# A change to a kernel

A Trainium2 kernel in raw Bass. Each change is traced through the code before it is run; then its result is given, and at the end why.

## The inputs

The reference program's inputs, by name, type and shape:

~~~text
L0_attn_x: float32 [16, 256, 128]
L0_attn_W_qkv: float32 [128, 384]
L0_attn_ln_gamma: float32 [8]
L0_attn_ln_beta: float32 [8]
L0_attn_W_proj: float32 [128, 128]
L0_attn_b_proj: float32 [128]
L0_ffn_Win: float32 [128, 64]
L0_ffn_bin_: float32 [64]
L0_ffn_W1: float32 [64, 16]
L0_ffn_b1: float32 [64, 16]
L0_ffn_W2: float32 [64, 16]
L0_ffn_b2: float32 [64]
L0_ffn_Wout: float32 [64, 128]
L0_ffn_bout: float32 [128]
L1_attn_Wq: float32 [128, 128]
L1_attn_bq: float32 [128]
L1_attn_Wk: float32 [128, 128]
L1_attn_bk: float32 [128]
L1_attn_Wv: float32 [128, 128]
L1_attn_bv: float32 [128]
L1_attn_Wo: float32 [128, 128]
L1_attn_bo: float32 [128]
L1_ffn_gamma: float32 [128]
L1_ffn_beta: float32 [128]
L1_ffn_w_q: float32 [2048, 128]
L1_ffn_keys: float32 [8, 32, 2, 128]
L1_ffn_key_in: float32 [1024, 128]
L1_ffn_key_out: float32 [1024, 128]
~~~

## The kernel

This version passes the check below. Parts that the changes do not touch are left out, as marked.

~~~python
import concourse.bass as bass
from concourse import mybir
from contextlib import ExitStack
import numpy as np
P = 128
D = 128
BATCH, SEQ = 16, 256
T = BATCH * SEQ
NT = T // P
HEADS, HD = 16, 8
WIN = 64
GT = 4
# ... lines 13 to 25 left out
PAIRS = HEADS // 2
def build(nc, A, out):
    fp32 = mybir.dt.float32
    ALU = mybir.AluOpType
    ACT = mybir.ActivationFunctionType
    X = mybir.AxisListType.X
    ctx = ExitStack()
    with ctx:
        def sb(name, shape):
            return ctx.enter_context(nc.sbuf_tensor(name, shape, fp32))
        def sem(name):
            return ctx.enter_context(nc.semaphore(name))
        def sems(stage, names):
            return {n: sem(f"{stage}_{n}") for n in names.split()}
        x_sb = sb("x_sb", [P, NT, D])
        xT = sb("xT", [P, T])
        ident = sb("ident", [P, P])
        hmask = sb("hmask", [P, HEADS])
        vmask = sb("vmask", [P, 2])
        headsel = sb("headsel", [P, 8, P])
        stats = sb("stats", [P, NT, 6])
        mdiff = sb("mdiff", [P, NT])
        negmean = sb("negmean", [P, NT])
        vareps = sb("vareps", [P, NT])
        stdev = sb("stdev", [P, NT])
        rstd = sb("rstd", [P, NT])
        xn = sb("xn", [P, 2, GT, D])
        win2 = sb("win2", [P, 2, M_FF])
        bin2 = sb("bin2", [P, 1])
        w1c = sb("w1c", [P, NJ])
        b1c = sb("b1c", [P, NJ])
        b1e = sb("b1e", [P, NJ])
        w2c = sb("w2c", [P, NJ])
        b2c = sb("b2c", [M_FF, 1])
        b2r = sb("b2r", [M_FF, P])
        wout2 = sb("wout2", [P, D])
        w2o = sb("w2o", [P, JPE, D])
        bout_bc = sb("bout_bc", [P, D])
        ffn_add = sb("ffn_add", [P, D])
        wqkv = sb("wqkv", [P, 3 * D])
        wproj = sb("wproj", [P, D])
# ... lines 67 to 74 stand in the diff
        bkc = sb("bkc", [P, 1])
        bq_bc = sb("bq_bc", [P, D])
        upper = sb("upper", [P, P])
        slots = sb("slots", [P, SLOTS])
        bv_bc = sb("bv_bc", [P, D])
        bo_bc = sb("bo_bc", [P, D])
        weff = sb("weff", [P, 2 * PH * NK])
        weffk = sb("weffk", [P, 2 * NK * PH])
        kinT = sb("kinT", [P, NCH, 4, NK])
        kout = sb("kout", [P, NCH, D])
        rowsD = sb("rowsD", [P, 2, 4, NE])
        pg = sb("pg", [P, 1])
        pb_ = sb("pb_", [P, 1])
        work = sb("work", [P, 26000])
        def cut(at, *shape):
            n = int(np.prod(shape))
            v = work[:, at:at + n]
            if len(shape) == 2:
                v = v.rearrange("p (a b) -> p a b", b=shape[1])
            if len(shape) == 3:
                v = v.rearrange("p (a b c) -> p a b c", b=shape[1], c=shape[2])
            if len(shape) == 4:
                v = v.rearrange("p (a b c d) -> p a b c d", b=shape[1], c=shape[2], d=shape[3])
            return v, at + n
        bank = [ctx.enter_context(nc.psum_tensor(f"bank{i}", [P, 512], fp32)) for i in range(8)]
        s_x = sem("s_x")
        s_id = sem("s_id")
        s_wf = sem("s_wf")
        s_w = sem("s_w")
        s_out = sem("s_out")
        s_go = sem("s_go")
        s_set = sem("s_set")
        s_setp = sem("s_setp")
# ... lines 108 to 114 stand in the diff
                        "tok o g cg y x dz")
        pk_dm = [sem("pk_dm0"), sem("pk_dm1")]
        last_x = {0: (s_x, 16 * NG)}
        last_x[1] = (ff["x"], 2 + NG)
        last_x[2] = (L0["x"], NP_)
        last_x[3] = (ff["x"], 2 + 2 * NG)
        last_x[4] = (pk["x"], 1 + NT)
        last_x[5] = (L1["x"], 1 + NP_)
        last_x[6] = (pk["x"], 1 + 2 * NT)
        h_ff, o = cut(0, 2, NJ, GW)
        hsum, _ = cut(o, 2, GW)
        xs0, o = cut(0, 2, 2 * P)
        qc0, o = cut(o, 512)
        sq0, o = cut(o, 512)
# ... lines 129 to 135 stand in the diff
        on0, o = cut(o, 2, P)
        oT0, o = cut(o, 2 * P)
        sum0, o = cut(o, 64)
        var0, o = cut(o, 64)
        sd0, o = cut(o, 64)
        rs0, o = cut(o, 64)
        mx0, o = cut(o, 4, 8)
        rec0, o = cut(o, 2, 16)
        assert o <= 20000, o
        sq1, o = cut(0, 2, SEQ)
        n2, o = cut(o, 2, SEQ)
        n2w, o = cut(o, 2, SEQ)
        m8, o = cut(o, 2, 8)
        selT, o = cut(o, 2, SEQ)
        sel, o = cut(o, 2, 2, P)
        rk, o = cut(o, 2, BATCH * HEADS)
        ones, o = cut(o, P)
        xs1, o = cut(o, SEQ)
        S1, o = cut(o, 2, 2, HEADS * SLOTS)
        Qn, o = cut(o, 2, P)
        QM1, o = cut(o, HEADS * SLOTS)
        kT1, o = cut(o, SEQ)
        Vs1, o = cut(o, 4, HEADS, HD + 1)
        E1, o = cut(o, PAIRS, SEQ)
        PT1, o = cut(o, PAIRS, 2, P)
        ST1, o = cut(o, PAIRS, SEQ)
        OSTEP = 48
        O1, o = cut(o, PAIRS, OSTEP)
        oT1, o = cut(o, 2, P)
        mx1, o = cut(o, PAIRS)
        rec1, o = cut(o, PAIRS, 2)
        assert o <= 26000, o
        NPAIR = NT // 2
        bnst, o = cut(0, 8, 6)
        bnmv, o = cut(o, 2)
        bnve, o = cut(o, 1)
        bnsd, o = cut(o, 1)
        bnrs, o = cut(o, 1)
        bna, o = cut(o, 1)
        bnb, o = cut(o, 1)
# ... lines 176 to 216 left out
        def _(sp):
# ... lines 218 to 225 left out
            for r in range(2):
                half = slice(r * M_FF, (r + 1) * M_FF)
# ... lines 228 to 237 left out
                load(dst[:, :], A[name].rearrange("(o d) -> o d", o=1).to_broadcast([P, D]))
            load(hmask[:, :], A["c_hmask"])
            load(upper[:, :], A["c_upper"])
            load(slots[:, :], A["c_slots"].rearrange("(o d) -> o d", o=1).to_broadcast([P, SLOTS]))
            load(vmask[:, :], A["c_vmask"])
            load(headsel[:, :, :], A["c_headsel"])
            load(wqkv[:, :], A["L0_attn_W_qkv"])
            load(wproj[:, :], A["L0_attn_W_proj"])
            for dst, name in ((gcol, "L0_attn_ln_gamma"), (bcol, "L0_attn_ln_beta")):
                load(dst[:, :], A[name].rearrange("(o d e) -> o d e", o=1, e=1).to_broadcast([HEADS, HD, 1]))
            for i, name in enumerate(("Wq", "Wk", "Wv", "Wo")):
                load(w1nat[:, i, :], A[f"L1_attn_{name}"])
            load(bqc[:, :], A["L1_attn_bq"].rearrange("(m o) -> m o", o=1))
            load(bkc[:, :], A["L1_attn_bk"].rearrange("(m o) -> m o", o=1))
            load(pg[:, :], A["L1_ffn_gamma"].rearrange("(m o) -> m o", o=1))
            load(pb_[:, :], A["L1_ffn_beta"].rearrange("(m o) -> m o", o=1))
            load(keysn, A["L1_ffn_keys"].rearrange("h k p d -> (h k p) d").rearrange("(c q) d -> q c d", q=P))
            load(wqn, A["L1_ffn_w_q"].rearrange("(c q) d -> q c d", q=P))
            load(kinn, A["L1_ffn_key_in"].rearrange("(c q) d -> q c d", q=P))
            for c in range(4):
                load(kout[c * NK:(c + 1) * NK, :, :],
                     A["L1_ffn_key_out"].rearrange("(i c j) d -> c i j d", c=4, j=NCH)[c])
            for n in range(2 * NT):
                sp.wait_ge(pk["T"], 2 * n + 1)
                for c in range(4):
                    r = slice(c * NK, (c + 1) * NK)
                    sp.dma_start(rowsD[r, n % 2, c, :], rowsT[r, n % 2, 1, :]).then_inc(pk_dm[n % 2], 16)
            ov = out.rearrange("b (c p) d -> p (b c) d", p=P)
            sp.wait_ge(*last_x[STAGES])
            for g in range(4):
                sp.dma_start(ov[:, g * 8:(g + 1) * 8, :], x_sb[:, g * 8:(g + 1) * 8, :]).then_inc(s_out, 16)
            sp.wait_ge(s_out, 64)
        @block.gpsimd
        def _(pool):
            def add_row(row, done):
                with pool.Fori(0, NG) as g:
                    xg = x_sb[:, bass.ds(g * GT, GT), :]
                    nc.gpsimd.tensor_tensor(xg, xg, row[:, :].unsqueeze(1).to_broadcast([P, GT, D]),
                                            ALU.add).then_inc(done, 1)
            def head_keys_0(s):
# ... lines 278 to 286 stand in the diff
                        pool.wait_ge(s["v"], u - 1)
                    nc.gpsimd.tensor_copy(xs0[:, par, :], xT[:, bass.ds(u * SEQ, SEQ)]).then_inc(s["xs"], 1)
                slot(0, 0)
                slot(1, 1)
                pair(0, 0)
                slot(2, 0)
                with pool.Fori(0, NP_ // 2 - 2) as i:
                    pair(2 * i + 1, 1)
                    slot(2 * i + 3, 1)
                    pair(2 * i + 2, 0)
                    slot(2 * i + 4, 0)
                pair(NP_ - 3, 1)
                slot(NP_ - 1, 1)
                pair(NP_ - 2, 0)
                pair(NP_ - 1, 1)
            def values(s):
                nc.gpsimd.tensor_copy(xs1, xT[:, 0:SEQ]).then_inc(s["xs"], 1)
                with pool.Fori(1, NP_) as b:
                    pool.wait_ge(s["qv"], b)
                    nc.gpsimd.tensor_copy(xs1, xT[:, bass.ds(b * SEQ, SEQ)]).then_inc(s["xs"], 1)
            def product_keys(s, f):
                pool.wait_ge(s["bsc"], 2 * f + 2)
                def pair(p):
                    nc.gpsimd.tensor_copy(xs5, xT[:, bass.ds(p * 2 * P, 2 * P)]).then_inc(s["xs"], 1)
                    pool.wait_ge(s["xs"], f * NPAIR + p + 1)
                    pool.sem_inc(s_go, 1)
                    nc.gpsimd.tensor_scalar(zT.rearrange("p (a c t) -> p a t c", a=2, c=4),
                                            xs5.rearrange("p (a t c) -> p a t c", a=2, c=4), bna[:, 0:1], bnb[:, 0:1], ALU.mult, ALU.add).then_inc(s["zt"], 1)
                pair(0)
                with pool.Fori(1, NPAIR) as p:
                    pool.wait_ge(s["o"], 4 * (f * NPAIR + p))
                    pool.wait_ge(s["sim"], 2 * (f * NPAIR + p))
                    pool.sem_inc(s_go, 1)
                    pair(p)
            nc.gpsimd.memset(rowsD[:, :, :, :], 0.0).then_inc(pk["dz"], 1)
            for k in range(STAGES):
                s = pr
                pool.wait_ge(s["tr"], 2 + (k + 1) * NG)
                if k == 0 or k == 2:
                    pool.wait_ge(s_set, SET_FFN)
                    add_row(ffn_add, ff["cb"])
                if k == 1:
                    pool.wait_ge(s_w, 16 * NW)
                    add_row(bproj_bc, L0["cb"])
                    pool.wait_ge(s["ev"], 2 + (k + 1) * NG)
                    head_keys_0(L0)
                if k == 4:
                    add_row(bo_bc, L1["cb"])
                    pool.wait_ge(s["ev"], 2 + (k + 1) * NG)
                    values(L1)
                if k == 3 or k == 5:
                    pool.wait_ge(pr["ev"], 2 + (k + 1) * NG)
                    product_keys(pk, (k - 3) // 2)
        @block.vector
        def _(dve):
            dve.sem_inc(pk["x"], 1)
            dve.sem_inc(ff["x"], 2)
            dve.sem_inc(L0["sub"], 4)
            dve.sem_inc(L0["on"], 1)
            dve.sem_inc(L1["x"], 1)
            def setup_ffn():
                dve.wait_ge(s_wf, 16 * NWF)
                nc.vector.tensor_scalar(b1e[:, :], w1c[:, :], bin2[:, 0:1], None, ALU.mult).then_inc(s_set, 1)
                dve.wait_ge(s_set, 1)
                nc.vector.tensor_tensor(b1e[:, :], b1e[:, :], b1c[:, :], ALU.add).then_inc(s_set, 1)
                nc.vector.tensor_copy(b2r[:, :], b2c[:, 0:1].to_broadcast([M_FF, P])).then_inc(s_set, 1)
                for j in range(JPE):
                    nc.vector.tensor_scalar(w2o[:, j, :], wout2[:, :], w2c[:, j:j + 1], None,
                                            ALU.mult).then_inc(s_set, 1)
                dve.wait_ge(s_ps, 1)
                nc.vector.tensor_tensor(ffn_add[:, :], bank[0][:, 0:D], bout_bc[:, :], ALU.add).then_inc(s_set, 1)
                dve.wait_ge(s_set, SET_FFN - 1)
# ... lines 359 to 366 stand in the diff
                for half in range(2):
                    nc.vector.tensor_copy(kinT[:, :, :, 16 * half:16 * (half + 1)].rearrange("p j c i -> p i c j"),
                                          bank[3 + half][:, :].rearrange("p (i c j) -> p i c j", c=4, j=NCH)).then_inc(s_set, 1)
                dve.wait_ge(s_ps, 3)
                nc.vector.tensor_copy(weff[:, :], bank[5][:, :]).then_inc(s_set, 1)
                nc.vector.tensor_copy(weffk[:, :].rearrange("p (q k h) -> p q h k", q=2, h=PH),
                                      bank[5][:, :].rearrange("p (q h k) -> p q h k", q=2, k=NK)).then_inc(s_set, 1)
                dve.wait_ge(s_set, SET_ALL)
            def statistics(first, count, s, updated):
                dve.wait_ge(s["x"], updated)
                dve.sem_inc(s_go, 1)
                for t in range(count):
                    nc.vector.bn_stats(stats[:, bass.ds(first + t, 1), :],
                                       x_sb[:, bass.ds(first + t, 1), :]).then_inc(pr["stat"], 1)
            def prep(k):
                s, base = pr, k * NG
                if k == 0:
                    dve.wait_ge(s_x, 16 * NG)
                    with dve.Fori(0, NT) as n:
                        nc.vector.bn_stats(stats[:, bass.ds(n, 1), :], x_sb[:, bass.ds(n, 1), :]).then_inc(s["stat"], 1)
                dve.wait_ge(s["stat"], (k + 1) * NT)
                even, odd = stats[:, :, 1], stats[:, :, 4]
                nc.vector.tensor_tensor(negmean[:, :], even, odd, ALU.add).then_inc(s["aggr"], 1)
                nc.vector.tensor_tensor(mdiff[:, :], even, odd, ALU.subtract).then_inc(s["aggr"], 1)
                nc.vector.tensor_tensor(vareps[:, :], stats[:, :, 2], stats[:, :, 5], ALU.add).then_inc(s["aggr"], 1)
                dve.wait_ge(s["aggr"], 3 * (k + 1))
                nc.vector.tensor_scalar(negmean[:, :], negmean[:, :], -0.5, None, ALU.mult).then_inc(s["nm"], 1)
                nc.vector.scalar_tensor_tensor(mdiff[:, :], mdiff[:, :], 0.25, mdiff[:, :], ALU.mult,
                                               ALU.mult).then_inc(s["sq"], 1)
                nc.vector.tensor_scalar(vareps[:, :], vareps[:, :], 1.0 / D, LN_EPS, ALU.mult,
                                        ALU.add).then_inc(s["sq"], 1)
                dve.wait_ge(s["sq"], 2 * (k + 1))
                nc.vector.tensor_tensor(vareps[:, :], vareps[:, :], mdiff[:, :], ALU.add).then_inc(s["ve"], 1)
                dve.wait_ge(s["sd"], k + 1)
                nc.vector.reciprocal(rstd[:, :], stdev[:, :]).then_inc(s["rstd"], 1)
                dve.wait_ge(s["rstd"], k + 1)
                dve.wait_ge(s["nm"], k + 1)
                def normalise(n, par):
                    dve.wait_ge(s["tr"], base + n + 1)
                    for t in range(GT):
                        c = n * GT + t
                        last = nc.vector.tensor_scalar(xn[:, par, t, :], x_sb[:, bass.ds(c, 1), :],
                                                       negmean[:, bass.ds(c, 1)], rstd[:, bass.ds(c, 1)],
                                                       ALU.add, ALU.mult)
# ... lines 411 to 414 left out
            def ffn(s, f):
                base = f * NG
                def sums(g, par):
                    if not (isinstance(g, int) and g < 2 and f == 0):
                        dve.wait_ge(s["o"], base + g + 1)
                    for i in range(NJ - JPE):
                        j = JPE + i
                        dve.wait_ge(s["h"], NJ * (base + g) + i + 1)
                        if i == 0:
                            nc.vector.tensor_scalar(hsum[:, par, :], h_ff[:, par, j, :], w2c[:, j:j + 1], None,
                                                    ALU.mult).then_inc(s["hs"], 1)
                        else:
                            dve.wait_ge(s["hs"], (NJ - JPE) * (base + g) + i)
                            nc.vector.scalar_tensor_tensor(hsum[:, par, :], h_ff[:, par, j, :], w2c[:, j:j + 1],
                                                           hsum[:, par, :], ALU.mult, ALU.add).then_inc(s["hs"], 1)
                def update(g, par):
                    dve.wait_ge(s["o"], base + g + 3)
                    dve.wait_ge(s["cb"], base + g + 1)
                    xg = x_sb[:, bass.ds(g * GT, GT), :].rearrange("p a b -> p (a b)")
                    nc.vector.scalar_tensor_tensor(xg, bank[4 + par][:, :], 0.5, xg, ALU.mult,
                                                   ALU.add).then_inc(s["x"], 1)
# ... lines 436 to 445 left out
            def l0(s):
# ... lines 447 to 449 left out
                last.then_inc(s["vb"], 1)
                qc = qc0.rearrange("p (h d) -> p h d", d=HD)
                def centre(u):
                    dve.wait_ge(s["qk"], u + 1)
                    qk = bank[4][:, :].rearrange("p (h d) -> p h d", d=HD)
                    nc.vector.tensor_reduce(sum0, qk, X, ALU.add).then_inc(s["rsum"], 1)
                    dve.wait_ge(s["rsum"], 2 * u + 1)
                    nc.vector.scalar_tensor_tensor(qc, sum0.unsqueeze(2).to_broadcast([P, 64, HD]), -1.0 / HD, qk,
                                                   ALU.mult, ALU.add).then_inc(s["cent"], 1)
                def variance(u):
                    dve.wait_ge(s["sq"], u + 1)
                    nc.vector.tensor_reduce(var0, sq0.rearrange("p (h d) -> p h d", d=HD), X,
                                            ALU.add).then_inc(s["rsum"], 1)
                    dve.wait_ge(s["rsum"], 2 * u + 2)
                    nc.vector.tensor_scalar(var0, var0, 1.0 / HD, LN_EPS, ALU.mult, ALU.add).then_inc(s["var"], 1)
                def scale(u):
                    dve.wait_ge(s["sd"], u + 1)
                    nc.vector.reciprocal(rs0, sd0).then_inc(s["rs"], 1)
                    dve.wait_ge(s["rs"], u + 1)
                    nc.vector.tensor_tensor(qn0.rearrange("p a (h d) -> p (a h) d", d=HD), qc,
                                            rs0.unsqueeze(2).to_broadcast([P, 64, HD]), ALU.mult).then_inc(s["qn"], 1)
                def values(u, par):
                    dve.wait_ge(s["v"], u + 1)
                    vps = bank[4][:, :].rearrange("p (w r d) -> p w r d", r=2, d=HD)
                    for r in range(2):
                        last = nc.vector.tensor_scalar(Vb0[:, par, :, r, 0:HD], vps[:, :, r, :], vmask[:, r:r + 1],
                                                       None, ALU.mult)
                    last.then_inc(s["vb"], 1)
                def queries(u, par):
                    dve.wait_ge(s["qt"], u + 1)
                    nc.vector.tensor_scalar(qT0[:, par, :], bank[4][:, 0:2 * P], gcol[:, 0:1], bcol[:, 0:1], ALU.mult,
                                            ALU.add).then_inc(s["qT"], 1)
                def less_max(u, t):
                    for hh in range(2):
                        at = 4 * u + 2 * t + hh
                        dve.wait_ge(s["st"], at + 1)
                        sv = bank[2 * t + hh][:, :].rearrange("p (h k) -> p h k", k=WIN)
                        nc.vector.tensor_reduce(mx0[:, 2 * t + hh, :], sv, X, ALU.max).then_inc(s["mx"], 1)
                    for hh in range(2):
                        at = 4 * u + 2 * t + hh
                        sv = bank[2 * t + hh][:, :].rearrange("p (h k) -> p h k", k=WIN)
                        dve.wait_ge(s["mx"], at + 1)
                        if not (isinstance(u, int) and u == 0):
                            dve.wait_ge(s["pt"], at - 3)
                        nc.vector.tensor_tensor(E0[:, t, hh, :].rearrange("p (h k) -> p h k", k=WIN), sv,
                                                mx0[:, 2 * t + hh, :].unsqueeze(2).to_broadcast([P, 8, WIN]),
                                                ALU.subtract).then_inc(s["sub"], 1)
                def normalise(u):
                    dve.wait_ge(s["pv"], 2 * u + 4)
                    ov = bank[7][:, 0:288].rearrange("p (t h e) -> p t h e", t=2, e=HD + 1)
                    nc.vector.reciprocal(rec0, ov[:, :, :, HD]).then_inc(s["rec"], 1)
                    dve.wait_ge(s["rec"], u + 1)
                    for t in range(2):
                        last = nc.vector.tensor_tensor(on0[:, t, :].rearrange("p (h d) -> p h d", d=HD),
                                                       ov[:, t, :, 0:HD],
                                                       rec0[:, t, :].unsqueeze(2).to_broadcast([P, HEADS, HD]),
                                                       ALU.mult)
                    last.then_inc(s["on"], 1)
                def update(u):
                    dve.wait_ge(s["y"], u + 1)
                    xu = x_sb[:, bass.ds(2 * u, 2), :].rearrange("p a b -> p (a b)")
                    nc.vector.tensor_tensor(xu, bank[6][:, 0:2 * P], xu, ALU.add).then_inc(s["x"], 1)
# ... lines 512 to 548 left out
            def l1(s):
# ... lines 550 to 574 left out
                nc.vector.memset(Vs1[:, :, :, HD], 1.0).then_inc(s["vb"], 1)
                dve.wait_ge(s["sel"], 2)
                dve.wait_ge(s["rm"], 1)
                for c in range(2):
                    nc.vector.tensor_tensor(rk[:, c, :], bank[c][:, 0:BATCH * HEADS],
                                            sel[:, c, :, :].rearrange("p a b -> p (a b)"), ALU.mult).then_inc(s["mr"], 1)
                dve.wait_ge(s["mr"], 4 * (rounds - 1) + 4)
                for c in range(2):
                    nc.vector.tensor_scalar(rk[:, c, :], rk[:, c, :], -1.0, None, ALU.add).then_inc(s["rk"], 1)
                def project(b, par):
                    dve.wait_ge(s["qv"], b + 1)
                    qv = bank[7][:, :].rearrange("p (c j d) -> p c j d", c=2, j=2)
                    nc.vector.tensor_tensor(Qn, qv[:, :, 0, :], bq_bc[:, :].unsqueeze(1).to_broadcast([P, 2, D]),
                                            ALU.add).then_inc(s["Qn"], 1)
                    for c in range(2):
                        last = nc.vector.tensor_tensor(Vs1[:, 2 * par + c, :, 0:HD],
                                                       qv[:, c, 1, :].rearrange("p (h d) -> p h d", d=HD),
                                                       bv_bc[:, :].rearrange("p (h d) -> p h d", d=HD), ALU.add)
                    last.then_inc(s["vb"], 1)
                def one_hot(b, par):
                    for c in range(2):
                        last = nc.vector.tensor_tensor(
                            S1[:, par, c, :].rearrange("p (h s) -> p h s", s=SLOTS),
                            slots[:, :].unsqueeze(1).to_broadcast([P, HEADS, SLOTS]),
                            rk[:, c, bass.ds(b * HEADS, HEADS)].unsqueeze(2).to_broadcast([P, HEADS, SLOTS]),
                            ALU.is_equal)
                    last.then_inc(s["S"], 1)
                def gathered(b):
                    for i in range(2):
                        dve.wait_ge(s["g"], 2 * b + i + 1)
                        nc.vector.scalar_tensor_tensor(
                            QM1[:, 512 * i:512 * (i + 1)].rearrange("p (h s) -> p h s", s=SLOTS),
                            bank[4 + i][:, :].rearrange("p (h s) -> p h s", s=SLOTS), HD ** -0.5,
                            hmask[:, 8 * i:8 * i + 8].unsqueeze(2).to_broadcast([P, 8, SLOTS]),
                            ALU.mult, ALU.mult).then_inc(s["QM"], 1)
                def maxima(b):
                    for i in range(4):
                        dve.wait_ge(s["sc"], 4 * b + i + 1)
                        nc.vector.tensor_reduce(mx1[:, 2 * i:2 * i + 2],
                                                bank[i][:, :].rearrange("p (g k) -> p g k", k=SEQ), X,
                                                ALU.max, negate=True).then_inc(s["mx"], 1)
# ... lines 616 to 620 left out
                def normalise(b):
                    dve.wait_ge(s["pv"], b + 1)
                    ov = bank[6][:, 0:PAIRS * 18].rearrange("p (g r e) -> p g r e", g=PAIRS, e=HD + 1)
                    nc.vector.reciprocal(rec1, ov[:, :, :, HD]).then_inc(s["rec"], 1)
                    dve.wait_ge(s["rec"], 2 * b + 1)
                    nc.vector.tensor_tensor(rec1, rec1, vmask[:, :].unsqueeze(1).to_broadcast([P, PAIRS, 2]),
                                            ALU.mult).then_inc(s["rec"], 1)
                    dve.wait_ge(s["rec"], 2 * b + 2)
                    nc.vector.tensor_tensor(O1[:, :, 0:2 * HD].rearrange("p g (r d) -> p g r d", r=2),
                                            ov[:, :, :, 0:HD], rec1.unsqueeze(3).to_broadcast([P, PAIRS, 2, HD]),
                                            ALU.mult).then_inc(s["on"], 1)
                def update(b):
                    dve.wait_ge(s["y"], b + 1)
                    xu = x_sb[:, bass.ds(2 * b, 2), :].rearrange("p a b -> p (a b)")
                    nc.vector.tensor_tensor(xu, bank[7][:, 0:2 * P], xu, ALU.add).then_inc(s["x"], 1)
# ... lines 636 to 662 left out
            def product_keys(s, f):
# ... lines 664 to 671 left out
                nc.vector.tensor_scalar(bnve, bnmv[:, 1:2], LN_EPS, None, ALU.add).then_inc(s["bve"], 1)
# ... lines 673 to 675 left out
                nc.vector.tensor_tensor(bna, pg[:, :], bnrs, ALU.mult).then_inc(s["bsc"], 1)
                dve.wait_ge(s["bsc"], 2 * f + 1)
                nc.vector.tensor_tensor(bnrs, bnmv[:, 0:1], bna, ALU.mult).then_inc(s["brs"], 1)
                dve.wait_ge(s["brs"], 2 * f + 2)
                nc.vector.tensor_tensor(bnb, pb_[:, :], bnrs, ALU.subtract).then_inc(s["bsc"], 1)
                def front(n, par):
                    dve.wait_ge(s["sim"], base + n + 1)
                    dve.sem_inc(s_go, 1)
# ... lines 684 to 688 left out
                    def rank_sums(at, a, na, b, nb):
# ... lines 690 to 692 left out
                        return nc.vector.tensor_tensor(cand[:, :, at:at + m], xa, yb, ALU.add)
# ... lines 694 to 702 left out
                    dve.sem_inc(s_go, 1)
# ... lines 704 to 708 left out
                    nc.vector.scalar_tensor_tensor(top8[:, par, :, 1], eq1, -FAR, top8[:, par, :, 1], ALU.mult,
                                                   ALU.add).then_inc(s["fx"], 1)
                    nc.vector.scalar_tensor_tensor(xrest, xmask, -FAR, keyed(0), ALU.mult, ALU.add).then_inc(s["xp"], 1)
                    dve.wait_ge(s["c8"], base + n + 1)
                    nc.vector.tensor_scalar(guard, c8[:, :, 0], -1.0, SPREAD, ALU.mult, ALU.add).then_inc(s["gd"], 1)
                    dve.wait_ge(s["fx"], base + n + 1)
                    nc.vector.tensor_tensor(rowblock(par, 2), twice(keyed(1)), best2(par, 0), ALU.add).then_inc(s["sr"], 1)
                    dve.wait_ge(s["gd"], base + n + 1)
                    nc.vector.scalar_tensor_tensor(negT[:, par, :], c8[:, :, 7], -1.0, guard, ALU.mult,
                                                   ALU.min).then_inc(s["nt"], 1)
                    dve.wait_ge(s["xp"], base + n + 1)
                    nc.vector.tensor_tensor(rowblock(par, 1), twice(xrest), best2(par, 1), ALU.add).then_inc(s["sr"], 1)
                    dve.wait_ge(s["nt"], base + n + 1)
                    nc.vector.tensor_tensor(cz, c8, negT[:, par, :].unsqueeze(2).to_broadcast([P, PH, 8]),
                                            ALU.add).then_inc(s["cz"], 1)
# ... lines 724 to 728 left out
                    nc.vector.tensor_reduce(zsum, cz, X, ALU.add).then_inc(s["z"], 1)
                    dve.wait_ge(s["z"], base + n + 1)
                    nc.vector.reciprocal(rz[:, par, :], zsum).then_inc(s["rz"], 1)
                def rows(n, par):
                    both = rows5[:, par, 1:3, :].rearrange("p a b -> p (a b)")
                    dve.wait_ge(s["E"], base + n + 1)
                    nc.vector.scalar_tensor_tensor(both, both, 1.0 - 5e-7, both, ALU.is_ge, ALU.mult).then_inc(s["W"], 1)
# ... lines 736 to 743 left out
                def combine(m, par, gpar):
# ... lines 745 to 747 left out
                    for half in range(2):
                        c = slice(half * 512, (half + 1) * 512)
                        dve.wait_ge(s["tok"], 2 * (base + m) + half + 1)
                        nc.vector.tensor_tensor(cg[:, par, c], bank[2 + half][:, :],
                                                G5[:, gpar, par * P + 64 * half:par * P + 64 * (half + 1), :]
                                                .rearrange("p t j -> p (t j)"),
                                                ALU.mult).then_inc(s["cg"], 1)
                def update(m, par):
                    dve.wait_ge(s["y"], base + m + 1)
                    xm = x_sb[:, bass.ds(m, 1), :].rearrange("p a b -> p (a b)")
                    nc.vector.scalar_tensor_tensor(xm, bank[6 + par][:, 0:D], 0.5, xm, ALU.mult,
                                                   ALU.add).then_inc(s["x"], 1)
# ... lines 760 to 780 left out
            for k in range(STAGES):
# ... lines 782 to 788 left out
                if k == 1:
                    l0(L0)
# ... lines 791 to 795 left out
        def _(act):
            def prep(k):
                s, base = pr, k * NG
                act.wait_ge(s["ve"], k + 1)
                nc.scalar.activation(stdev[:, :], vareps[:, :], ACT.Sqrt).then_inc(s["sd"], 1)
# ... lines 801 to 816 left out
            def l0(s):
                def squares(u):
                    act.wait_ge(s["cent"], u + 1)
                    nc.scalar.activation(sq0, qc0, ACT.Square).then_inc(s["sq"], 1)
                def roots(u):
                    act.wait_ge(s["var"], u + 1)
                    nc.scalar.activation(sd0, var0, ACT.Sqrt).then_inc(s["sd"], 1)
                def keys(u):
                    act.wait_ge(s["qT"], u + 1)
                    act.wait_ge(s["kM"], u)
                    nc.scalar.activation(kR0, bank[4][:, 2 * P:4 * P], ACT.Copy).then_inc(s["kT"], 1)
                def exponentials(u, t):
                    for hh in range(2):
                        act.wait_ge(s["sub"], 4 * u + 2 * t + hh + 5)
                        nc.scalar.activation(E0[:, t, hh, :], E0[:, t, hh, :], ACT.Exp).then_inc(s["ex"], 1)
                def evacuate(u, t):
                    for hh in range(2):
                        act.wait_ge(s["pt"], 4 * u + 2 * t + hh + 1)
                        act.wait_ge(s["pv"], 2 * u + t + 1)
                        at = 8 * t + 4 * hh
                        nc.scalar.activation(PT0[:, at:at + 4, :].rearrange("p a b -> p (a b)"),
                                             bank[5 + hh][:, :], ACT.Copy).then_inc(s["pe"], 1)
                def outputs(u):
                    act.wait_ge(s["ot"], u + 1)
                    nc.scalar.activation(oT0, bank[5][:, 0:2 * P], ACT.Copy).then_inc(s["oe"], 1)
                def pair(u, back=True, one=True, two=True):
# ... lines 843 to 850 left out
                    if two:
                        keys(u + 2)
                    if one:
                        exponentials(u + 1, 0)
                for u in range(2):
                    squares(u)
                    roots(u)
                    keys(u)
# ... lines 859 to 867 left out
            def l1(s):
# ... lines 869 to 874 left out
                def keys(b):
                    act.wait_ge(s["k"], b + 1)
                    nc.scalar.activation(kT1, bank[6][:, SEQ:2 * SEQ], ACT.Identity,
                                         bias=bkc[:, 0:1]).then_inc(s["kT"], 1)
                def exponentials(b):
                    for i in range(4):
                        act.wait_ge(s["mx"], 4 * b + i + 1)
# ... lines 882 to 884 left out
                        last.then_inc(s["ex"], 1)
                def evacuate(b):
                    for i in range(4):
                        act.wait_ge(s["pt"], 4 * b + i + 1)
                        nc.scalar.activation(PT1[:, 2 * i:2 * i + 2, :, :].rearrange("p a b c -> p (a b c)"),
                                             bank[4 + i % 2][:, :], ACT.Copy).then_inc(s["pe"], 1)
                def outputs(b):
                    act.wait_ge(s["sca"], b + 1)
                    nc.scalar.activation(oT1.rearrange("p a b -> p (a b)"), bank[7][:, 0:2 * P],
                                         ACT.Copy).then_inc(s["oe"], 1)
                def sequence(b, first=False, last=False):
# ... lines 896 to 898 left out
                    if not last:
                        keys(b + 1)
                    evacuate(b)
                keys(0)
# ... lines 903 to 907 left out
            def product_keys(s, f):
# ... lines 909 to 911 left out
                def exponentials(n, par):
# ... lines 913 to 916 left out
                    act.sem_inc(s_go, 1)
# ... lines 918 to 922 left out
                def scale(n, par):
                    act.wait_ge(s["rz"], base + n + 1)
                    act.sem_inc(s_go, 1)
# ... lines 926 to 930 left out
                def gelu(p, gpar, u):
# ... lines 932 to 935 left out
                    act.sem_inc(s_go, 1)
# ... lines 937 to 954 left out
            act.sem_inc(L0["pe"], 2)
            act.sem_inc(pr["ev"], 2)
            for k in range(STAGES):
                prep(k)
                if k == 0:
                    act.wait_ge(s_set, 2)
                if k in (0, 2):
                    ffn(ff, k // 2)
                if k == 1:
                    l0(L0)
# ... lines 965 to 969 left out
        def _(pe):
            def setup_ffn():
                pe.wait_ge(s_wf, 16 * NWF)
                pe.wait_ge(s_set, 3)
                nc.tensor.matmul(bank[0][:, 0:D], b2r[:, :], wout2[0:M_FF, :], start=True,
                                 stop=True).then_inc(s_ps, 1)
                pe.wait_ge(s_set, SET_W2O)
            def turn_weights():
                pe.wait_ge(s_w, 16 * NW)
                for i in range(4):
                    c = slice(i * P, (i + 1) * P)
# ... lines 981 to 985 left out
            def fold_keys():
                pe.wait_ge(s_set, SET_KEYS)
# ... lines 988 to 994 left out
                pe.wait_ge(s_set, SET_ALL)
# ... lines 996 to 1013 left out
            def ffn(s, f):
# ... lines 1015 to 1018 left out
                def project_out(n, par):
# ... lines 1020 to 1022 left out
                    for t in range(GT):
                        c = slice(t * P, (t + 1) * P)
                        for j in range(JPE):
                            nc.tensor.matmul(bank[4 + par][:, c], h_ff[:, par, j, c], w2o[:, j, :],
                                             start=(j == 0), stop=False)
                        last = nc.tensor.matmul(bank[4 + par][:, c], hsum[:, par, c], wout2[:, :], start=False,
                                                stop=True)
                    last.then_inc(s["o"], 1)
                project_in(0, 0)
                project_in(1, 1)
                project_out(0, 0)
                with pe.Fori(1, NG // 2) as i:
                    project_in(2 * i, 0)
                    project_out(2 * i - 1, 1)
                    project_in(2 * i + 1, 1)
                    project_out(2 * i, 0)
                project_out(NG - 1, 1)
            def l0(s):
                def project(u, par):
                    pe.wait_ge(s["xs"], u + 1)
                    if not (isinstance(u, int) and u == 0):
                        pe.wait_ge(s["qT"], u)
                        pe.wait_ge(s["kT"], u)
                    for t in range(2):
                        last = nc.tensor.matmul(bank[4][:, t * 2 * D:(t + 1) * 2 * D], xs0[:, par, t * P:(t + 1) * P],
                                                wqkv[:, 0:2 * D], start=True, stop=True)
                    last.then_inc(s["qk"], 1)
                def values(u, par, left):
                    pe.wait_ge(s["cent"], left)
                    for w in range(4):
                        for r in range(2):
                            last = nc.tensor.matmul(bank[4][r * WIN:(r + 1) * WIN, w * D:(w + 1) * D],
                                                    xs0[:, par, w * WIN:(w + 1) * WIN], wqkv[:, 2 * D:3 * D],
                                                    start=True, stop=True)
                    last.then_inc(s["v"], 1)
                def turn_qk(u, valued):
                    pe.wait_ge(s["qn"], u + 1)
                    pe.wait_ge(s["vb"], valued)
                    for j in range(2):
                        for t in range(2):
                            last = nc.tensor.transpose(bank[4][:, (2 * j + t) * P:(2 * j + t + 1) * P],
                                                       qn0[:, 2 * t + j, :], ident[:, :])
                    last.then_inc(s["qt"], 1)
                def scores(u, par, t):
# ... lines 1067 to 1080 stand in the diff
                        pe.wait_ge(s["pe"], 4 * u + 2 * t + hh + 1)
                        if t == 1 and hh == 1 and not (isinstance(u, int) and u == 0):
                            pe.wait_ge(s["x"], u)
                        for j in range(4):
                            last = nc.tensor.transpose(bank[5 + hh][:, j * P:(j + 1) * P],
                                                       E0[:, t, hh, j * P:(j + 1) * P], ident[:, :])
                        last.then_inc(s["pt"], 1)
                def weigh(u, par, t):
                    pe.wait_ge(s["pe"], 4 * u + 2 * t + 4)
                    pe.wait_ge(s["vb"], u + 2)
                    pe.wait_ge(s["on"], u + 1)
                    vb = Vb0.rearrange("p a (w c) r e -> p a w c (r e)", w=4)
                    for c in range(8):
                        for half in range(2):
                            last = nc.tensor.matmul(bank[7][half * WIN:(half + 1) * WIN,
                                                            t * 144 + c * 18:t * 144 + (c + 1) * 18],
                                                    PT0[:, 8 * t + c, half * WIN:(half + 1) * WIN],
                                                    vb[:, par, 2 * t + half, c, :], start=True, stop=True)
                    last.then_inc(s["pv"], 1)
                def turn_outputs(u, last=False):
                    pe.wait_ge(s["on"], u + 2)
                    pe.wait_ge(s["pe"], 4 * u + 6 if last else 4 * u + 7)
                    for t in range(2):
                        last = nc.tensor.transpose(bank[5][:, t * P:(t + 1) * P], on0[:, t, :], ident[:, :])
                    last.then_inc(s["ot"], 1)
                def outputs(u, last=False):
                    pe.wait_ge(s["oe"], u + 1)
                    pe.wait_ge(s["cb"], NG)
                    pe.wait_ge(s["pe"], 4 * u + 6 if last else 4 * u + 8)
                    for t in range(2):
                        last = nc.tensor.matmul(bank[6][:, t * D:(t + 1) * D], oT0[:, t * P:(t + 1) * P],
                                                wproj[:, :], start=True, stop=True)
                    last.then_inc(s["y"], 1)
                def pair(u, par, back=True, one=True, two=True):
                    scores(u, par, 1)
                    if two:
                        project(u + 2, par)
                    turn(u, 0)
                    if back:
# ... lines 1120 to 1134 left out
                pe.wait_ge(s["qT"], 1)
                pe.wait_ge(s["kT"], 1)
# ... lines 1137 to 1139 left out
                pe.wait_ge(s["qT"], 2)
                pe.wait_ge(s["kT"], 2)
# ... lines 1142 to 1150 left out
            def l1(s):
                pe.wait_ge(s_set, SET_W1T)
                for half in range(2):
# ... lines 1154 to 1168 left out
                    pe.sem_inc(s["pn"], 1)
# ... lines 1170 to 1177 left out
                nc.tensor.matmul(bank[0][:, 0:BATCH * HEADS], upper[:, :], picked[:, 0, :], start=True, stop=True)
                nc.tensor.matmul(bank[1][:, 0:BATCH * HEADS], upper[:, :], picked[:, 1, :], start=True, stop=False)
                nc.tensor.matmul(bank[1][:, 0:BATCH * HEADS], ones, picked[:, 0, :], start=False,
                                 stop=True).then_inc(s["rm"], 1)
                def project(b):
                    pe.wait_ge(s["xs"], b + 1)
                    if not (isinstance(b, int) and b < 2):
                        pe.wait_ge(s["oe"], b - 1)
# ... lines 1186 to 1202 left out
                def scores(b):
                    pe.wait_ge(s["kT"], b + 1)
# ... lines 1205 to 1220 left out
                def turn(b):
                    for i in range(4):
                        pe.wait_ge(s["ex"], 4 * b + i + 1)
# ... lines 1224 to 1231 left out
                        last.then_inc(s["pt"], 1)
                def weigh(b, par, last=False):
                    pe.wait_ge(s["pe"], 4 * b + 4)
                    pe.wait_ge(s["vb"], b + 2)
                    if last:
                        pe.wait_ge(s["oe"], b)
                    else:
                        pe.wait_ge(s["kT"], b + 2)
                    for g in range(PAIRS):
                        for c in range(2):
                            mm = nc.tensor.matmul(bank[6][:, g * 18:(g + 1) * 18], PT1[:, g, c, :],
                                                  Vs1[:, 2 * par + c, 2 * g:2 * g + 2, :], start=(c == 0),
                                                  stop=(c == 1))
                    mm.then_inc(s["pv"], 1)
                def scatter(b):
                    pe.wait_ge(s["on"], b + 1)
# ... lines 1248 to 1257 left out
                def outputs(b, valued):
                    pe.wait_ge(s["oe"], b + 1)
                    pe.wait_ge(s["cb"], NG)
                    pe.wait_ge(s["vb"], valued)
# ... lines 1262 to 1287 left out
            def product_keys(s, f):
                base = f * NT
                def similarities(p, par):
# ... lines 1291 to 1293 left out
                    pe.sem_inc(s_go, 1)
# ... lines 1295 to 1297 left out
                def experts(p, u):
                    unit = 4 * (f * NPAIR + p) + u
                    pe.wait_ge(s["xs"], f * NPAIR + p + 1)
                    if not (f == 0 and isinstance(p, int) and p == 0 and u < 2):
                        pe.wait_ge(s["g"], unit - 1)
                    pe.sem_inc(s_go, 1)
# ... lines 1304 to 1308 left out
                def products(n, par, pair):
# ... lines 1310 to 1313 left out
                    for half in range(2):
                        if not (f == 0 and isinstance(n, int) and n == 0):
                            pe.wait_ge(s["cg"], 2 * (base + n) - 1 + half)
                        pe.sem_inc(s_go, 1)
# ... lines 1318 to 1323 left out
                def outputs(m, par):
# ... lines 1325 to 1327 left out
                    pe.sem_inc(s_go, 1)
# ... lines 1329 to 1355 left out
            pe.sem_inc(pr["tr"], 2)
            pe.sem_inc(ff["o"], 2)
            pe.sem_inc(L1["sq_used"], 2)
            pe.sem_inc(L0["pv"], 2)
            for k in range(STAGES):
# ... lines 1361 to 1365 left out
                if k == 1:
                    fold_keys()
                    l0(L0)
# ... lines 1369 to 1376 left out
def constants():
# ... lines 1378 to 1380 left out
    c["c_hmask"] = (head[:, None] == np.arange(HEADS)[None]).astype(np.float32)
    c["c_vmask"] = (p[:, None] // WIN == np.arange(2)[None]).astype(np.float32)
# ... lines 1383 to 1402 left out
~~~

## The check

Each version is built for the chip and then run in the instruction-level simulator with its race detector on. The run must end, and the outputs must be finite and agree with the reference within bounds. A version can fail by a data race, a semaphore race, a deadlock, NaN or inf, wrong values, a read of memory that it has not written, or a refusal by the build. The simulator fills memory that was never written with NaN and refuses most reads of bytes that still belong to an earlier tile.

## Change 1, to the kernel above

~~~diff
--- before.py
+++ after.py
@@ -67,8 +67,9 @@
         bproj_bc = sb("bproj_bc", [P, D])
         gcol = sb("gcol", [P, 1])
         bcol = sb("bcol", [P, 1])
-        gk = sb("gk", [P, HEADS])
-        bk16 = sb("bk16", [P, HEADS])
+        hm4 = sb("hm4", [P, 4])
+        gk = sb("gk", [P, 4])
+        bk = sb("bk", [P, 4])
         w1nat = sb("w1nat", [P, 4, D])
         w1T = sb("w1T", [P, 4, D])
         bqc = sb("bqc", [P, 1])
@@ -108,7 +109,7 @@
         s_ps = sem("s_ps")
         pr = sems("pr", "stat aggr nm ve sd rstd xn tr ev sq")
         ff = sems("ff", "s h hs o cb x")
-        L0 = sems("l0", "kM xs qk v cent sq rsum var sd rs qn qt qT kT st mx sub ex pt pe pv vb rec on ot oe y cb x")
+        L0 = sems("l0", "hm kM xs qk v cent sq rsum var sd rs qn qt qT kT st mx sub ex pt pe pv vb rec on ot oe y cb x")
         L1 = sems("l1", "sq_used pq psq pn nc mr selT str sel rk rm xs S qv k Qn vb kT g QM sc mx ex sT sTe pt pe pv "
                         "rec oz on sca oe y cb x")
         pk = sems("pk", "bst bag bve bsd brs bsc xs zt sim m8 cand eq xm c8 fx xp gd nt sr cz ez z rz O E Os W T "
@@ -129,7 +130,7 @@
         qn0, o = cut(o, 4, P)
         qT0, o = cut(o, 2, 2 * P)
         kR0, o = cut(o, 2 * P)
-        kM0, o = cut(o, 2 * HEADS, 2 * P)
+        kM0, o = cut(o, 2, 4, 2 * P)
         E0, o = cut(o, 2, 2, 512)
         PT0, o = cut(o, 16, P)
         Vb0, o = cut(o, 2, 32, 2, 9)
@@ -278,9 +279,9 @@
                 def pair(u, par):
                     pool.wait_ge(s["kT"], u + 1)
                     pool.sem_inc(s_go, 1)
-                    for h in range(HEADS):
-                        last = nc.gpsimd.tensor_scalar(kM0[:, HEADS * par + h, :], kR0, gk[:, h:h + 1],
-                                                       bk16[:, h:h + 1], ALU.mult, ALU.add)
+                    for j in range(4):
+                        last = nc.gpsimd.tensor_scalar(kM0[:, par, j, :], kR0, gk[:, j:j + 1], bk[:, j:j + 1],
+                                                       ALU.mult, ALU.add)
                     last.then_inc(s["kM"], 1)
                 def slot(u, par):
                     if not (isinstance(u, int) and u < 2):
@@ -359,8 +360,11 @@
                 nc.vector.tensor_scalar(ffn_add[:, :], ffn_add[:, :], 0.5, None, ALU.mult).then_inc(s_set, 1)
             def setup_rest():
                 dve.wait_ge(s_w, 16 * NW)
-                nc.vector.tensor_scalar(gk[:, :], hmask[:, :], gcol[:, 0:1], None, ALU.mult).then_inc(s_set, 1)
-                nc.vector.tensor_scalar(bk16[:, :], hmask[:, :], bcol[:, 0:1], None, ALU.mult).then_inc(s_set, 1)
+                nc.vector.tensor_reduce(hm4[:, :], hmask[:, :].rearrange("p (g j) -> p j g", j=4), X,
+                                        ALU.add).then_inc(L0["hm"], 1)
+                dve.wait_ge(L0["hm"], 1)
+                nc.vector.tensor_scalar(gk[:, :], hm4[:, :], gcol[:, 0:1], None, ALU.mult).then_inc(s_set, 1)
+                nc.vector.tensor_scalar(bk[:, :], hm4[:, :], bcol[:, 0:1], None, ALU.mult).then_inc(s_set, 1)
                 dve.wait_ge(s_ps, 2)
                 nc.vector.tensor_copy(w1T[:, :, :].rearrange("p a b -> p (a b)"), bank[1][:, :]).then_inc(s_set, 1)
                 nc.vector.tensor_copy(keysT, bank[2][:, :]).then_inc(s_set, 1)
@@ -1067,14 +1071,16 @@
                     pe.wait_ge(s["kM"], u + 1)
                     pe.wait_ge(s["qT"], u + 1)
                     pe.wait_ge(s["sub"], 4 * u + 2 * t + 2)
-                    km = kM0.rearrange("p (a h) q -> p a h q", a=2)
-                    for hh in range(2):
-                        for half in range(2):
-                            keys = slice(t * P + half * WIN, t * P + (half + 1) * WIN)
-                            last = nc.tensor.matmul(bank[2 * t + hh][half * WIN:(half + 1) * WIN, :],
-                                                    qT0[:, par, keys], km[:, par, 8 * hh:8 * hh + 8, keys],
-                                                    start=True, stop=True)
-                        last.then_inc(s["st"], 1)
+                    for gl in range(2):
+                        for hh in range(2):
+                            r = slice((2 * hh + gl) * 32, (2 * hh + gl + 1) * 32)
+                            for half in range(2):
+                                keys = slice(t * P + half * WIN, t * P + (half + 1) * WIN)
+                                last = nc.tensor.matmul(
+                                    bank[2 * t + hh][half * WIN:(half + 1) * WIN, gl * 4 * WIN:(gl + 1) * 4 * WIN],
+                                    qT0[r, par, keys], kM0[r, par, :, keys], start=True, stop=True)
+                            if gl == 1:
+                                last.then_inc(s["st"], 1)
                 def turn(u, t):
                     for hh in range(2):
                         pe.wait_ge(s["ex"], 4 * u + 2 * t + hh + 1)
~~~

### Trace

1. Hunks in order.
   - `hm4` [P,4] is new. `gk` shrinks to [P,4], and `bk` [P,4] replaces `bk16`.
   - Semaphore `hm` is added to L0.
   - `kM0` goes from (32, 256) to (2, 4, 256), so every later L0 cut moves down.
   - Pool `pair` writes 4 slabs instead of 16.
   - `setup_rest` reduces `hmask` into `hm4`, waits on `hm`, then makes `gk` and `bk`.
   - PE `scores` now contracts over 32 partitions per matmul. It makes 8 matmuls over banks 2t and 2t+1 instead of 4.

2. Is `hm4` the right mask? `hmask[:, :].rearrange("p (g j) -> p j g", j=4)` is [P,4,4], and X sums over g. Partition p belongs to head p//8, so `hm4[p, j]` is 1 exactly when (p//8)%4 == j. For p=0..7 that is j=0, for p=40..47 (head 5) j=1, for p=120..127 (head 15) j=3. The input is fp32 in SBUF and the output is fp32, which is legal for VectorE.

3. Are `hm4`, `gk` and `bk` ordered? `dve.wait_ge(s_w, 16 * NW)` covers the `hmask`, `gcol` and `bcol` loads. The reduce increments `hm` to 1 and `dve.wait_ge(L0["hm"], 1)` follows. Nothing else shown increments `hm`, and the setup is outside the Fori loops. Both tensor_scalars still increment `s_set` once each, so the SET constants still count the same number. Pool reads `gk` and `bk` after `kT`, which ACT increments after `qT`. DVE increments `qT` after its `wait_ge(s_set, SET_ALL)`. Not every link of that chain is printed: the place where `setup_rest` is called is left out.

4. Do the smaller cuts overlap something live? `kM0` drops from 8192 to 2048 fp32, so `E0`, `PT0`, `Vb0` and the rest move down 6144 elements, partly onto `h_ff` or `hsum` of stage 0. `h_ff` starts at 0. `Vb0` is written by DVE inside l0, after DVE's stage 0 updates. Each of those waited `s["o"]` at base+g+3, where o starts at 2, so the last one needs all 8 `project_out` calls to be finished. PE has then read `h_ff` and `hsum`. `E0` is written by DVE after that, and `PT0` by ACT after `pt`, which derives from `E0`. Going into stage 2, the writes of `h_ff` depend on normalised x. That depends on `s["x"]` of L0 and so on `y`, which follows every weigh. The setup cuts in lines 176 to 216 are not shown. The sum stays below the old one and `assert o <= 20000` still holds.

5. Does Pool write every byte that PE reads? For par 0, j=0..3 fills `kM0[:, 0, j, :]`, 128 partitions by 256. PE reads `kM0[r, par, :, keys]`, which is [32,4,64] inside those. At u=0,t=0 the key slices are 0:64 and 64:128; at t=1 they are 128:192 and 192:256. PE waits `kM` u+1, and the increment is on the fourth Pool write. Pool instructions are no barrier between cores, but each core finishes its own writes in its queue, and the last instruction's completion joins all eight cores. No unwritten read arises. In the middle trip u=3, par=1, the half was last read by scores of u=1, and the wait chain for its reuse is not altered.

6. Are the values right? For hh=0,gl=0, r=0:32 holds heads 0..3, and columns 0:256 of bank 2t take j=0..3 at 64 each. For hh=0,gl=1, r=32:64 holds heads 4..7, into columns 256:512. For hh=1, r=64:96 and 96:128 give heads 8..15 in bank 2t+1. `less_max` reads "(h k)" with h=0..7, so the head order matches. Masked partitions inside a group contribute zero, and the partitions dropped were zero before. Each matmul is one whole group with start=True. Clearing the bits of the bank when gl=1 starts leaves the gl=0 data in place, and nothing accumulates afterwards.

7. Do the semaphores keep their meaning? `st` rises only at gl==1, hh=0 then hh=1, two per call as before. For u=0,t=0 that is 1 and 2, and `less_max` waits 1 and 2. Overwriting banks needs `sub` at 4u+2t+2. With the initial 4, u=1,t=0 needs 6, which is four increments of credit plus the two subtracts of u=0,t=0 on banks 0 and 1. The gl=0 write to bank 2t+1 is also after that wait. The Trainium skill's tensor-engine page says matmuls finish in program order, so the gl=1 completion also covers gl=0 for the reader.

8. Are the operands legal? Start partitions 0, 32, 64 and 96 of `qT0` and `kM0` match each other, and the output starts are 0 or 64. Each output is 64 partitions by 256 fp32 columns, 1024 bytes inside one 2048-byte bank. K=32 and M=64 rest on 32-aligned strips. No refusal follows from this.

9. Do two of these matmuls touch one bank at the same time? With t=0 the order is: rows 0:32 into bank 0, both halves; rows 64:96 into bank 1, both halves; rows 32:64 into bank 0 columns 256:512, both halves; rows 96:128 into bank 1. Before the change every matmul of `scores` used all 128 rows, so there was a single row tile. Now partitions 0:64 of bank 0 are written from row tile 0 and, four instructions later, from row tile 32. No wait or semaphore lies between them. The tensor-engine page says matmuls on distinct row groups run concurrently, starting about 4 ns apart. At 256 columns each runs far longer than four such gaps.

10. Does queue order rescue step 9? The PSUM page of the Trainium skill warns that different row tiles may not access one PSUM bank at the same time, that software must order them, and that two TensorE writes from different row tiles of one tiling mode into one bank × quadrant raise the collision error at 4 or more fp32 columns. Disjoint columns do not help, since the conflict is by bank × quadrant. In-order start and finish allow overlap in the middle. Putting `gl` outermost inserts two bank 1 matmuls, but those are on row tile 64 and hold back neither row tile 0 nor row tile 32. Rows 64:96 against 96:128 in bank 1 repeats the pattern. Nothing printed separates the pairs.

11. Weighing. Mask, values, counts, aliasing and bounds all hold on the printed lines. The remaining fault is the unordered same-bank write from two row tiles, first met at `scores(0, par, 0)`. The residual doubt is whether the race detector treats two TensorE writes in queue order as ordered; if it does, nothing else seen would stop this version. The forecast is a PSUM bank conflict reported as a race.

Verdict before the run: it fails with a data race (chance of passing: 42 in 100).

### Result

The version failed with a data race.

~~~text
PsumBankConflict: PSUM bank conflict (core 0): PE WRITE(bank0) and the earlier PE WRITE(bank0) both use PSUM bank 0, partitions 0-31, and nothing orders them: the earlier instruction is PE instruction #254 and engine PE is only synchronized with PE instructions through #249. PSUM collision: two Tensor Engine matmuls from different row tiles (stationary operands at SBUF partitions 0 and 32, tiling mode 32x64) write the same PSUM bank quadrant (partitions 0-63 and 0-63) without ordering. The PE array runs different row tiles of one tiling mode concurrently; on trn2 this is NRT error 1004 (PSUM_COLLISION) at 4 or more fp32 columns per matmul and silently wrong sums at 1-2 columns.
Prior Instruction I-5895 :  PE Matmult wait:S[l0_sub]>=2 out=[dt.float32@bank0_set:[[512, 64], [1, 256]]] in=[dt.float32@work_set+2816:[[26000, 32], [256, 4], [1, 64]], dt.float32@work_set+2048:[[26000, 32], [1, 64]]] start_tensor_calc=True stop_tensor_calc=True tile_size=(32, 64) tile_position=(0, 0) 
Current Instruction I-5899 :  PE Matmult out=[dt.float32@bank0_set+256:[[512, 64], [1, 256]]] in=[dt.float32@work_set+834816:[[26000, 32], [256, 4], [1, 64]], dt.float32@work_set+834048:[[26000, 32], [1, 64]]] start_tensor_calc=True stop_tensor_calc=True tile_size=(32, 64) tile_position=(32, 0) 
~~~

## Trying a fix

Steps 9 and 10 found this: the message's `bank0_set` write at tile_position (0, 0), I-5895, is the `gl=0` matmul, and I-5899 at (32, 0) is `gl=1`. One repair is a completion wait between the `gl` passes, which serves bank 1 and `t=1` too.

~~~diff
--- before.py
+++ after.py
@@ -110,5 +110,5 @@
         pr = sems("pr", "stat aggr nm ve sd rstd xn tr ev sq")
         ff = sems("ff", "s h hs o cb x")
-        L0 = sems("l0", "hm kM xs qk v cent sq rsum var sd rs qn qt qT kT st mx sub ex pt pe pv vb rec on ot oe y cb x")
+        L0 = sems("l0", "hm rg kM xs qk v cent sq rsum var sd rs qn qt qT kT st mx sub ex pt pe pv vb rec on ot oe y cb x")
         L1 = sems("l1", "sq_used pq psq pn nc mr selT str sel rk rm xs S qv k Qn vb kT g QM sc mx ex sT sTe pt pe pv "
                         "rec oz on sca oe y cb x")
@@ -1073,4 +1073,6 @@
                     pe.wait_ge(s["sub"], 4 * u + 2 * t + 2)
                     for gl in range(2):
+                        if gl == 1:
+                            pe.wait_ge(s["rg"], 2 * u + t + 1)
                         for hh in range(2):
                             r = slice((2 * hh + gl) * 32, (2 * hh + gl + 1) * 32)
@@ -1082,4 +1084,6 @@
                             if gl == 1:
                                 last.then_inc(s["st"], 1)
+                            elif hh == 1:
+                                last.then_inc(s["rg"], 1)
                 def turn(u, t):
                     for hh in range(2):
~~~

The last `gl=0` matmul raises `rg` once per call, and matmuls finish in order, so the wait for `2 * u + t + 1` covers both banks. Across calls, `sub` already follows `st`. The count needs calls in the order that `st` already assumes, and a later increment follows this wait. The new risks are one more semaphore and one more computed count in the loop. A fault in left-out lines could still show, but a pass is likely. Chance of passing: 88 in 100.

The patched version passed the check.

The pass confirms that one `rg` wait per `scores` call orders the `gl` pairs for the checker; the patched version was not run on a chip. The patch cures the fault and keeps all of the change. It gives up overlap between the passes, including that of bank 1's `gl=0` matmuls with bank 0's `gl=1` matmuls. The call order that its count needs rests partly on left-out lines.

## Why change 1 failed

The rule is on the Trainium skill's PSUM page: writes from different row tiles of one tiling mode into one bank × quadrant need ordering, and disjoint columns do not help. In `scores` of the earlier passing kernel each matmul contracted all 128 rows, so there was one row tile. A chip is exposed too: the same page reports error 1004 at 4 or more fp32 columns per matmul, and these have 256. This kernel was not run there.

The trace in hindsight. The forecast was right, and by the reported cause. Steps 9 and 10 decided it, and they hold: step 10 rightly refused queue order and disjoint columns as protection. The doubt in step 11 is settled: the race detector does not treat TensorE queue order as ordering two writes from different row tiles of one tiling mode into one PSUM bank × quadrant. The patched version passed with a completion wait between the `gl` passes, so nothing else in the change failed the check. Recounted: `kM0` 8192 to 2048 elements, 6144 less; `project_out` credit 2 plus 8 against a wait of 10; `sub` 6 at u=1, t=0. Step 3 rested on the unprinted call place of `setup_rest`, and step 4 left the setup cuts unseen. The bank 1 pair in step 10 follows from the same code, but the message does not name it.

To carry over. When a matmul over all rows is split into smaller row tiles, list for each PSUM bank and quadrant which row tiles of one tiling mode write it, and require either one row tile per bank and quadrant or a real wait or an explicit drain between them; disjoint columns and TensorE queue order do not suffice.
